# A change to a kernel

A Trainium2 kernel in raw Bass. Each change is traced through the code before it is run; then its result is given, and at the end why.

## The inputs

The reference program's inputs, by name, type and shape:

~~~text
x: float32 [50000, 128]
src: int32 [50000]
dst: int32 [50000]
edge_type_3: int32 [50000]
edge_type_8: int32 [50000]
L0_gnn_Wq: float32 [256, 128]
L0_gnn_bq: float32 [256]
L0_gnn_Wk: float32 [256, 128]
L0_gnn_bk: float32 [256]
L0_gnn_Wv: float32 [256, 128]
L0_gnn_bv: float32 [256]
L0_gnn_edge_emb: float32 [3, 256]
L0_gnn_Wo: float32 [128, 256]
L0_gnn_bo: float32 [128]
L1_gnn_weight: float32 [8, 128, 128]
L1_gnn_self_loop_weight: float32 [128, 128]
L1_gnn_bias: float32 [128]
~~~

## The kernel

This version passes the check below. Parts that the changes do not touch are left out, as marked.

~~~python
import concourse.bass as bass
from concourse import mybir
from contextlib import ExitStack
F32 = mybir.dt.float32
I32 = mybir.dt.int32
ALU = mybir.AluOpType
ACT = mybir.ActivationFunctionType
AX = mybir.AxisListType
P = 128
D = 128
H = 8
DH = 32
# ... lines 13 to 15 left out
T3 = 3
R = 8
J = 4
BF16 = mybir.dt.bfloat16
NT = 7
NB = -(-E // (P * J))
COLS = NB * J
ROWS = NB * P * J
EG = 4
G = P // EG
TOK = EG * H
# ... lines 27 to 30 left out
def is_past(b, k):
    return not isinstance(b, int) or b >= k
def exists(b, n=NB):
    return not isinstance(b, int) or 0 <= b < n
def counts(eng, *values):
    return [v if isinstance(v, int) else eng.to_reg(v) for v in values]
def build(nc, x, src, dst, et3, et8, wqT, bqR, wkT, bkR, wvT, bvR, embT, woT, bo, wrel, wself, bias1, out):
# ... lines 38 to 42 left out
    with ctx:
        def sb(name, shape, dt=F32):
            return ctx.enter_context(nc.sbuf_tensor(name, shape, dt))
        def sem(name):
            return ctx.enter_context(nc.semaphore(name))
        ident = sb("ident", [P, P])
# ... lines 49 to 56 left out
        part_f = sb("part_f", [P, 1])
        minus_half = sb("minus_half", [P, 2 * NT])
        zeros = sb("zeros", [P, D])
        wq = sb("wq", [P, HID])
# ... lines 61 to 66 stand in the diff
        b_rows = sb("b_rows", [BR, 3, 2 * P], BF16)
        head_cols = sb("head_cols", [BR, 4, P], BF16)
        head_no = sb("head_no", [P, 4, P], I32)
        TR = SPLIT * T3
        bo3 = sb("bo3", [TR, D])
        type_f = sb("type_f", [TR, 1, D])
        type_out = sb("type_out", [TR, 1, D], BF16)
        split_part = sb("split_part", [BR, 3, 2 * P], BF16)
        split_rest = sb("split_rest", [BR, 3, 2 * P])
        split_mask = sb("split_mask", [BR, SPLIT + 1])
        type_of_row = sb("type_of_row", [P, 1])
        w_rel = sb("w_rel", [P, R, D])
        w_self = sb("w_self", [P, D])
        b_self = sb("b_self", [P, D])
        raw = sb("raw", [P, 4, COLS], I32)
        gather_idx = sb("gather_idx", [P, NB, 2 * J], I32)
# ... lines 83 to 88 left out
        g_idx = sb("g_idx", [P, 2 * J], I32)
# ... lines 90 to 94 left out
        hg = sb("hg", [P, 2 * J, D])
        hTs = sb("hTs", [P, J * P])
        hTd = sb("hTd", [P, J * P])
# ... lines 98 to 100 left out
        own_sc = sb("own_sc", [P, G * TOK])
        sc = sb("sc", [P, G, H])
        mx = sb("mx", [P, G])
        cen = sb("cen", [P, G, H])
        ex = sb("ex", [P, G, H])
        den = sb("den", [P, G])
# ... lines 107 to 116 stand in the diff
        edge_p2 = sb("edge_p2", [P, 3 * J], BF16)
        same = sb("same", [P, J, P])
        same_b = sb("same_b", [P, J, P])
        earlier = sb("earlier", [P, J, P])
# ... lines 121 to 125 left out
        type_hot = sb("type_hot", [TR, J * P], BF16)
        out_e = sb("out_e", [P, J, D])
        summed = sb("summed", [P, J, D])
# ... lines 129 to 131 left out
        psum = pb("psum", [P, 8 * 512])
        ps_a = psum[:, 0:1024]
        ps_b = psum[:, 1024:2048]
        ps_c = psum[:, 2048:3072]
        ps_d = psum[:, 3072:3584]
        ps_e = psum[:, 3584:4096]
# ... lines 138 to 141 left out
        loaded = sem("loaded")
        pads_ready = sem("pads_ready")
        const_pool = sem("const_pool")
        const_ready = sem("const_ready")
        tables_ready = sem("tables_ready")
        type_psum = sem("type_psum")
        x1_set = sem("x1_set")
# ... lines 149 to 155 stand in the diff
        hTd_ready = sem("hTd_ready")
        q_psum = sem("q_psum")
        k_psum = sem("k_psum")
# ... lines 159 to 162 left out
        v_ready = sem("v_ready")
        s_psum = sem("s_psum")
        soft = sem("soft")
# ... lines 166 to 174 stand in the diff
        same_ready = sem("same_ready")
        hot_ready = sem("hot_ready")
# ... lines 177 to 180 left out
        sidx_ready = sem("sidx_ready")
        o_psum = sem("o_psum")
        o_ready = sem("o_ready")
        sum_psum = sem("sum_psum")
        sum_ready = sem("sum_ready")
        added = sem("added")
        class NodeSems:
            def __init__(self, name):
                self.loaded = [sem(f"{name}_loaded{u}") for u in range(4)]
# ... lines 190 to 223 left out
        sum2 = sem("sum2")
# ... lines 225 to 236 left out
        r_T = [hTs, hTd]
        r_edge = [edge_f, edge_f2]
        r_parts = [edge_p, edge_p2]
        r_same = [same, same_b]
# ... lines 241 to 254 stand in the diff
        def _(sp):
            def node_rows(t, n):
                return t[bass.ds(n * (P * NT), P * NT), :].rearrange("(p k) d -> p k d", k=NT)
            sp.wait_ge(pads_ready, 1)
            sp.dma_start(x1[N:N + P, :], zeros[:]).then_inc(x1_set, 16)
            sp.dma_start(x1[N + P:ROWS, :], zeros[0:ROWS - N - P, :]).then_inc(x1_set, 16)
            def load_x(n, u):
# ... lines 262 to 265 left out
                if isinstance(n, int) and n == NN - 1:
# ... lines 267 to 269 left out
                    sp.dma_start(n_x[u][0:TAIL], x[n * P * NT:n * P * NT + TAIL * NT, :].rearrange(
                        "(p k) d -> p k d", k=NT)).then_inc(first.loaded[u], 16)
                else:
                    sp.dma_start(n_x[u], node_rows(x, n)).then_inc(first.loaded[u], 16)
# ... lines 274 to 281 left out
            def first_body(n, u):
# ... lines 283 to 285 left out
                if exists(n - 2, NN):
                    sp.wait_ge(first.loaded[(u + 2) % 4], arrived)
# ... lines 288 to 292 left out
            with sp.Fori(4, NN - 7, 4) as n:
                for u in range(4):
# ... lines 295 to 312 stand in the diff
                    if is_past(n, 4):
                        sp.wait_ge(second.h, free)
                    sp.dma_start(n_x[u], node_rows(x1, n)).then_inc(second.loaded[u], 16)
# ... lines 316 to 356 left out
        def _(pool):
# ... lines 358 to 363 left out
            nc.gpsimd.memset(minus_half[:], -0.5).then_inc(const_pool, 1)
            nc.gpsimd.iota(head_no[:], [[1, 4], [0, P]], base=0, channel_multiplier=0).then_inc(const_pool, 1)
            pool.wait_ge(const_pool, CONSTS)
# ... lines 367 to 386 left out
            nc.gpsimd.memset(flat(a_blk), 0.0).then_inc(blocks_zero, 1)
            def gather(b, slots):
# ... lines 389 to 401 stand in the diff
                if is_past(b, 1) or j > 0:
                    pool.wait_ge(added, before)
                nc.gpsimd.indirect_dma_start(
# ... lines 405 to 436 stand in the diff
                nc.gpsimd.indirect_dma_start(
                    hg[:, J * u + j, :], None, h2,
                    bass.IndirectOffsetOnAxis(ap=g_idx[:, J * u + j:J * u + j + 1], axis=0)
                ).then_inc(gathered2[u], 16)
            def gather2_may_start(b, u):
                now, before = counts(pool, b + 1, b - 1)
                pool.wait_ge(const_pool, CONSTS)
                pool.wait_ge(g2idx, now)
                if is_past(b, 2):
                    pool.wait_ge(rT_psum, before)
            def scatter2(b, u, j):
                before, = counts(pool, 16 * (J * b + j))
                pool.wait_ge(const_pool, CONSTS)
                if is_past(b, 1) or j > 0:
                    pool.wait_ge(added2, before)
                nc.gpsimd.indirect_dma_start(
                    agg, bass.IndirectOffsetOnAxis(ap=r_idx[u][:, j:j + 1], axis=0),
                    r_sum[u][:, j, :], None, compute_op=ALU.add).then_inc(added2, 16)
            def body2(b, u):
# ... lines 456 to 484 stand in the diff
            def then(ins):
                prep_n[0] += 1
                ins.then_inc(prep, 1)
                dve.wait_ge(prep, prep_n[0])
            nc.vector.memset(zeros[:], 0.0)
            dve.wait_ge(const_pool, CONSTS)
# ... lines 491 to 494 left out
            nc.vector.tensor_scalar(ident[:], col_less_row[:], 0.0, None, ALU.is_equal).then_inc(pads_ready, 1)
# ... lines 496 to 499 left out
            nc.vector.tensor_tensor(head_cols[:], edge_of_row[0:BR, 0:1].unsqueeze(2).to_broadcast([BR, 4, P]),
                                    head_no[0:BR], ALU.is_equal).then_inc(const_ready, 1)
            def node_moments(s, n, u):
                v = u % 2
                dve.wait_ge(s.loaded[u], 16 * (n // 4 + 1) if isinstance(n, int) else n * 4 + 16 - 4 * u)
# ... lines 505 to 531 left out
            dve.wait_ge(loaded, 16 * LOADS)
            def by_batch(t):
                return t.rearrange("p (b j) -> p b j", j=J)
            for s in range(2):
# ... lines 536 to 541 left out
                then(nc.vector.tensor_copy(tab[:, :, 2 * J:3 * J], by_batch(raw[:, 2 + s, :])))
                parts = (src_parts, dst_parts)[s]
                nc.vector.tensor_copy(parts[:, :, 2 * J:3 * J], by_batch(raw[:, 2 + s, :]))
                then(nc.vector.tensor_scalar(key_bits[:], raw[:, s, :], 255, None, ALU.bitwise_and))
                nc.vector.tensor_tensor(parts[:, :, 0:J], key, by_batch(key_bits[:]), ALU.subtract)
                then(nc.vector.tensor_copy(parts[:, :, J:2 * J], by_batch(key_bits[:])))
            def masks(rows):
                n = rows // SPLIT
                then(nc.vector.tensor_scalar(split_mask[0:rows, 3:4], part_f[0:rows], float(n), None, ALU.is_ge))
                then(nc.vector.tensor_scalar(split_mask[0:rows, 2:3], part_f[0:rows], float(2 * n), None, ALU.is_ge))
                then(nc.vector.tensor_tensor(split_mask[0:rows, 1:2], split_mask[0:rows, 3:4], split_mask[0:rows, 2:3],
                                             ALU.subtract))
                then(nc.vector.tensor_scalar(split_mask[0:rows, 0:1], part_f[0:rows], float(n), None, ALU.is_lt))
            def split(full, parts, rows, part, rest):
                then(nc.vector.tensor_copy(part, full))
                then(nc.vector.tensor_scalar(parts, part, split_mask[0:rows, 0:1], None, ALU.mult))
                last = full
                for n in (1, 2):
                    then(nc.vector.tensor_tensor(rest, last, part, ALU.subtract))
                    then(nc.vector.tensor_copy(part, rest))
                    then(nc.vector.scalar_tensor_tensor(parts, part, split_mask[0:rows, n:n + 1], parts,
                                                        ALU.mult, ALU.add))
                    last = rest
            masks(BR)
            split(b_in[:], b_rows[:], BR, split_part[:], split_rest[:])
            masks(TR)
            then(nc.vector.tensor_tensor(type_of_row[0:TR], split_mask[0:TR, 3:4], split_mask[0:TR, 2:3], ALU.add))
            then(nc.vector.scalar_tensor_tensor(type_of_row[0:TR], type_of_row[0:TR], -float(T3), part_f[0:TR],
                                                ALU.mult, ALU.add))
            dve.wait_ge(type_psum, 1)
            then(nc.vector.tensor_tensor(type_f[:, 0, :], ps_d[0:TR, 0:D], bo3[:], ALU.add))
            split(type_f[:], type_out[:], TR, split_part[0:TR, 0:1, 0:D], split_rest[0:TR, 0:1, 0:D])
# ... lines 574 to 580 stand in the diff
                sv = ps_a[:].rearrange("p (n e) -> p n e", e=EG)
                ov = own_sc[:].rearrange("p (n e) -> p n e", e=EG)
                own = own_edge[:].unsqueeze(1).to_broadcast([P, G * H, EG])
                dve.wait_ge(s_psum, b + 1)
                nc.vector.tensor_tensor(ov, sv, own, ALU.mult).then_inc(soft, 1)
            def softmax(b):
                ov = own_sc[:].rearrange("p (n e) -> p n e", e=EG)
                av = a_tok[:].rearrange("p (n e) -> p n e", e=EG)
                own = own_edge[:].unsqueeze(1).to_broadcast([P, G * H, EG])
                dve.wait_ge(soft, 8 * b + 1)
                nc.vector.tensor_reduce(sc[:].rearrange("p g h -> p (g h)"), ov, AX.X, ALU.add).then_inc(soft, 1)
                dve.wait_ge(soft, 8 * b + 2)
                nc.vector.tensor_reduce(mx[:], sc[:], AX.X, ALU.max).then_inc(soft, 1)
                dve.wait_ge(soft, 8 * b + 3)
# ... lines 595 to 600 stand in the diff
                nc.vector.reciprocal(rden[:], den[:]).then_inc(soft, 1)
                dve.wait_ge(soft, 8 * b + 6)
                nc.vector.tensor_tensor(pr[:], ex[:], rden[:].unsqueeze(2).to_broadcast([P, G, H]), ALU.mult
                                        ).then_inc(soft, 1)
                dve.wait_ge(soft, 8 * b + 7)
                nc.vector.tensor_tensor(av, pr[:].rearrange("p g h -> p (g h)").unsqueeze(2).to_broadcast([P, G * H, EG]),
                                        own, ALU.mult).then_inc(soft, 1)
            def turn_values(b):
                dve.wait_ge(v_ready, b + 1)
                if is_past(b, 1):
                    dve.wait_ge(m_psum, b)
# ... lines 612 to 621 stand in the diff
                    dve.wait_ge(key_kept, b)
                nc.vector.tensor_copy(edge_p[:], src_parts[:, bass.ds(b, 1), :].rearrange("p b j -> p (b j)")
                                      ).then_inc(parts_ready, 1)
                nc.vector.tensor_copy(edge_f[:], src_tab[:, bass.ds(b, 1), :].rearrange("p b j -> p (b j)")
                                      ).then_inc(edge_ready, 1)
            def repeats(b):
                dve.wait_ge(edge_ready, b + 1)
                dve.wait_ge(rows_psum, b + 1)
                if is_past(b, 1):
                    dve.wait_ge(sum_psum, b)
                nc.vector.tensor_tensor(same[:], ps_a[:, 0:512].rearrange("p (j e) -> p j e", j=J),
                                        edge_f[:, 0:J].unsqueeze(2).to_broadcast([P, J, P]), ALU.is_equal
                                        ).then_inc(same_ready, 1)
                if is_past(b, 1):
                    dve.wait_ge(o_psum, b)
                nc.vector.tensor_scalar(type_hot[:], ps_a[0:TR, 512:1024], type_of_row[0:TR], None, ALU.is_equal
                                        ).then_inc(hot_ready, 1)
                dve.wait_ge(same_ready, b + 1)
                nc.vector.tensor_tensor(earlier[:], same[:], lower[:].unsqueeze(1).to_broadcast([P, J, P]), ALU.mult
                                        ).then_inc(earlier_ready, 1)
                dve.wait_ge(earlier_ready, b + 1)
                nc.vector.tensor_reduce(count[:], earlier[:], AX.X, ALU.add).then_inc(count_ready, 1)
                dve.wait_ge(count_ready, b + 1)
                nc.vector.scalar_tensor_tensor(moved[:], count[:], 0.0, edge_f[:, J:2 * J], ALU.is_gt, ALU.mult
                                               ).then_inc(moved_ready, 1)
                dve.wait_ge(moved_ready, b + 1)
                nc.vector.tensor_tensor(s_keys[:, bass.ds(b, 1), :].rearrange("p b j -> p (b j)"), moved[:],
                                        edge_f[:, 0:J], ALU.add).then_inc(key_kept, 1)
            def scatter_rows(b):
                dve.wait_ge(key_kept, b + 1)
                if is_past(b, 1):
                    dve.wait_ge(added, 16 * J * b)
# ... lines 654 to 680 stand in the diff
                if is_past(n, 2):
                    dve.wait_ge(nself_out[v], n * 8 - 8 * v)
                nc.vector.tensor_tensor(n_out[v], n_self_ps(v), b_self[:].unsqueeze(1).to_broadcast([P, NT, D]),
                                        ALU.add).then_inc(nself, 1)
# ... lines 685 to 782 left out
            def fin(n, u, parts):
# ... lines 784 to 786 left out
                nc.vector.scalar_tensor_tensor(f_out[u][0:parts], f_agg[u][0:parts], 0.0, f_x[u][0:parts],
                                               ALU.max, ALU.add).then_inc(fin_done, 1)
# ... lines 789 to 796 left out
        def _(act):
            act.wait_ge(pads_ready, 1)
            whole = E // COLS
            for i, t in enumerate((src, dst, et3, et8)):
                full = t[0:whole * COLS].rearrange("(p c) -> p c", c=COLS)
                act.dma_start(raw[0:112, i, :], full[0:112, :]).then_inc(loaded, 16)
                act.dma_start(raw[112:whole, i, :], full[112:whole, :]).then_inc(loaded, 16)
                act.dma_start(raw[whole:whole + 1, i, 0:E - whole * COLS],
                              t[whole * COLS:E].rearrange("(a c) -> a c", a=1)).then_inc(loaded, 16)
            act.dma_start(wq[:], wqT).then_inc(loaded, 16)
# ... lines 807 to 812 stand in the diff
            act.dma_start(w_self[:], wself).then_inc(loaded, 16)
            act.dma_start(b_self[:], bias1.rearrange("(a d) -> a d", a=1).to_broadcast([P, D])).then_inc(loaded, 16)
            for n, b in enumerate((bqR, bkR, bvR)):
                act.dma_start(b_in[:, n, :], b).then_inc(loaded, 16)
# ... lines 817 to 827 left out
            with act.Fori(4, NN - 3, 4) as n:
                for u in range(4):
                    normalise(first, n + u, u)
            def tile_sums(b):
# ... lines 832 to 864 stand in the diff
                    act.wait_ge(vT_ready, b)
                nc.scalar.copy(by_group(v_tok), by_head(ps_c[:])).then_inc(v_ready, 1)
            def edge_out(b):
                act.wait_ge(o_psum, b + 1)
                if is_past(b, 1):
# ... lines 870 to 897 stand in the diff
            def node_body(n, u):
                v = u % 2
# ... lines 900 to 903 left out
                if exists(n - 1, NN):
# ... lines 905 to 907 left out
                    nc.scalar.copy(n_T[1 - v][:, 0:NT * P], n_T_ps(1 - v)).then_inc(nT_ready, 1)
# ... lines 909 to 914 left out
            def rel_turned(b, u):
# ... lines 916 to 918 left out
                nc.scalar.copy(r_T[u][:], ps_d[:]).then_inc(rT_ready, 1)
            def rel_sums(b, u):
# ... lines 921 to 927 stand in the diff
                if exists(b + 1):
                    rel_turned(b + 1, 1 - u)
# ... lines 930 to 938 left out
        def _(pe):
            pe.wait_ge(loaded, 16 * LOADS)
            pe.wait_ge(const_ready, 1)
            for a in range(2):
# ... lines 943 to 962 stand in the diff
                    for h in range(4 * half, 4 * half + 4):
                        for s in range(4):
# ... lines 965 to 976 stand in the diff
                    pe.wait_ge(v_ready, b)
                projection(ps_c, 0, wq, lambda j: hTs[:, P * j:P * (j + 1)], q_psum)
            def values(b):
                turned = hTd[:].rearrange("d (j n c e) -> d c n j e", j=J, c=4, e=EG)
# ... lines 981 to 992 stand in the diff
                    last = nc.tensor.matmul(ps_a[TOK * c:TOK * (c + 1), P * (g // 4):P * (g // 4 + 1)],
                                            q_tok[:, TOK * g:TOK * (g + 1)],
                                            k_blk[:, g].rearrange("p j t -> p (j t)"), start=True, stop=True)
                last.then_inc(s_psum, 1)
# ... lines 997 to 1003 stand in the diff
                    last = nc.tensor.matmul(ps_b[DH * j:DH * (j + 1), P * g8:P * (g8 + 1)],
                                            vT[:, TOK * n:TOK * (n + 1)],
                                            a_blk[:, n].rearrange("p c t -> p (c t)"), start=True, stop=True)
                last.then_inc(m_psum, 1)
            def key_rows(dest, parts, j):
                for k in range(2):
                    last = nc.tensor.matmul(dest, parts[:, J * k + j:J * k + j + 1].to_broadcast([P, P]), ident_b[:],
                                            start=(k == 0), stop=(k == 1))
# ... lines 1012 to 1019 stand in the diff
                    key_rows(ps_a[:, P * j:P * (j + 1)], edge_p, j)
                    last = nc.tensor.matmul(ps_a[:, 512 + P * j:512 + P * (j + 1)],
                                            edge_p[:, 2 * J + j:2 * J + j + 1].to_broadcast([P, P]), ident_b[:],
# ... lines 1023 to 1068 stand in the diff
            def node_body(n, u):
                v = u % 2
                if exists(n, NN):
# ... lines 1072 to 1074 left out
                    for k in range(NT):
                        last = nc.tensor.transpose(n_T_ps(v)[:, P * k:P * (k + 1)], n_h[v][:, k, :], ident[:])
                    last.then_inc(nT_psum, 1)
                if exists(n - 1, NN):
# ... lines 1079 to 1081 left out
                    for k in range(NT):
                        last = nc.tensor.matmul(n_self_ps(1 - v)[:, k, :], n_T[1 - v][:, P * k:P * (k + 1)], w_self[:],
                                                start=True, stop=True)
                    last.then_inc(nself_psum, 1)
# ... lines 1086 to 1091 left out
            def rel_turn(b, u):
# ... lines 1093 to 1095 left out
                for j in range(J):
                    last = nc.tensor.transpose(ps_d[:, P * j:P * (j + 1)], hg[:, J * u + j, :], ident[:])
                last.then_inc(rT_psum, 1)
            def rel_rows(b, u):
# ... lines 1100 to 1102 left out
                for j in range(J):
                    last = key_rows(ps_e[:, P * j:P * (j + 1)], r_parts[u], j)
                last.then_inc(rows2_psum, 1)
            def rel_products(b, u, js):
                if 0 in js:
                    pe.wait_ge(rT_ready, b + 1)
                for j in js:
# ... lines 1110 to 1112 left out
                    for a in range(2):
                        last = nc.tensor.matmul(y[:, 512 * a:512 * (a + 1)], r_T[u][:, P * j:P * (j + 1)],
# ... lines 1115 to 1117 left out
            def rel_sums(b, u):
# ... lines 1119 to 1122 left out
                for j in range(J):
                    last = nc.tensor.matmul(ps_c[:, P * j:P * (j + 1)], r_same[u][:, j, :], r_sel[u][:, j, :],
# ... lines 1125 to 1145 left out
def kernel(**inputs):
# ... lines 1147 to 1150 left out
    def turned(name):
        return np.ascontiguousarray(np.asarray(inputs[name]).T)
# ... lines 1153 to 1173 left out
~~~

## The check

Each version is built for the chip and then run in the instruction-level simulator with its race detector on. The run must end, and the outputs must be finite and agree with the reference within bounds. A version can fail by a data race, a semaphore race, a deadlock, NaN or inf, wrong values, a read of memory that it has not written, or a refusal by the build. The simulator fills memory that was never written with NaN and refuses most reads of bytes that still belong to an earlier tile.

## Change 1, to the kernel above

~~~diff
--- before.py
+++ after.py
@@ -61,6 +61,7 @@
         wk = sb("wk", [P, HID])
         wv = sb("wv", [P, HID])
         wo = sb("wo", [P, 2, D])
+        wo_strips = sb("wo_strips", [P, H, D])
         emb = sb("emb", [P, 2, SPLIT * T3])
         BR = SPLIT * 4
         b_in = sb("b_in", [BR, 3, 2 * P])
@@ -107,10 +108,11 @@
         rden = sb("rden", [P, G])
         pr = sb("pr", [P, G, H])
         a_tok = sb("a_tok", [P, G * TOK])
+        a_turned = sb("a_turned", [P, G, TOK])
         a_blk = sb("a_blk", [P, G, 4, TOK])
         vT = sb("vT", [P, G * TOK])
         m_strip = sb("m_strip", [P, H, P])
-        m_dense = sb("m_dense", [P, 2, J, P])
+        summed_b = sb("summed_b", [P, J, D])
         edge_f = sb("edge_f", [P, 3 * J])
         edge_f2 = sb("edge_f2", [P, 3 * J])
         edge_p = sb("edge_p", [P, 3 * J], BF16)
@@ -149,7 +151,8 @@
         prep = sem("prep")
         block = ctx.enter_context(nc.Block())
         gidx_ready = sem("gidx_ready")
-        gathered = sem("gathered")
+        gathered_s = sem("gathered_s")
+        gathered_d = sem("gathered_d")
         hT_psum_s = sem("hT_psum_s")
         hT_psum_d = sem("hT_psum_d")
         hTs_ready = sem("hTs_ready")
@@ -166,9 +169,9 @@
         ex_ready = sem("ex_ready")
         vT_ready = sem("vT_ready")
         aT_ready = sem("aT_ready")
+        a_blocked = sem("a_blocked")
         m_psum = sem("m_psum")
         m_ready = sem("m_ready")
-        m_moved = sem("m_moved")
         edge_ready = sem("edge_ready")
         parts_ready = sem("parts_ready")
         rows_psum = sem("rows_psum")
@@ -241,14 +244,14 @@
         r_sel = [out_e, out_b]
         r_idx = [s_idx, s_idx_b]
         r_key = [mx[:, 0:J], den[:, 0:J]]
-        r_sum = [summed[:], m_dense[:, 0]]
+        r_sum = [summed, summed_b]
         r_picked = [own_sc, a_tok, q_tok, v_tok]
         f_x = [piece(big[0], J * u, J) for u in range(2)]
         f_agg = [piece(big[0], J * (2 + u), J) for u in range(2)]
         f_out = [piece(big[1], J * u, J) for u in range(2)]
         TAIL = (N - (NN - 1) * P * NT) // NT
         TAIL_ROWS = N - (NN - 1) * P * NT - TAIL * NT
-        LOADS = 24
+        LOADS = 28
         PREP_STEPS = 35
         CONSTS = 8
         @block.sync
@@ -295,18 +298,6 @@
                     first_body(n + u, u)
             for n in range(NN - 4, NN + 2):
                 first_body(n, n % 4)
-            def move_messages(b):
-                now, = counts(sp, b + 1)
-                if is_past(b, 1):
-                    sp.wait_ge(o_psum, b)
-                sp.wait_ge(m_ready, now)
-                for j in range(J):
-                    for q in range(4):
-                        sp.dma_start(m_dense[DH * q:DH * (q + 1), :, j, :],
-                                     m_strip[DH * j:DH * (j + 1), q::4, :]).then_inc(m_moved, 16)
-            move_messages(0)
-            with sp.Fori(1, NB) as b:
-                move_messages(b)
             def node_body(n, u):
                 free, normal, summed_up = counts(sp, NT * (n - 3), NT * (n - 1), n - 3)
                 if exists(n, NN):
@@ -389,13 +380,19 @@
                 for s in slots:
                     nc.gpsimd.indirect_dma_start(
                         hg[:, s, :], None, h1,
-                        bass.IndirectOffsetOnAxis(ap=g_idx[:, s:s + 1], axis=0)).then_inc(gathered, 16)
-            def gather_may_start(b):
+                        bass.IndirectOffsetOnAxis(ap=g_idx[:, s:s + 1], axis=0)
+                    ).then_inc(gathered_s if s < J else gathered_d, 16)
+            def targets_may_be_gathered(b):
                 now, before = counts(pool, b + 1, b)
                 pool.wait_ge(const_pool, CONSTS)
                 pool.wait_ge(gidx_ready, now)
                 if is_past(b, 1):
                     pool.wait_ge(hT_psum_d, before)
+            def sources_may_be_gathered(b):
+                before, = counts(pool, b)
+                pool.wait_ge(const_pool, CONSTS)
+                if is_past(b, 1):
+                    pool.wait_ge(hT_psum_s, before)
             def scatter(b, j):
                 before, = counts(pool, 16 * (J * b + j))
                 pool.wait_ge(const_pool, CONSTS)
@@ -405,32 +402,38 @@
                     x1, bass.IndirectOffsetOnAxis(ap=s_idx[:, j:j + 1], axis=0),
                     summed[:, j, :], None, compute_op=ALU.add).then_inc(added, 16)
             def body(i):
-                add, fetch = exists(i - 3), exists(i + 2)
+                add, fetch = exists(i - 2), exists(i + 2)
+                if fetch:
+                    targets_may_be_gathered(i + 2)
+                    gather(i + 2, (J, J + 1))
                 if add:
-                    pool.wait_ge(sum_ready, i - 2)
-                    pool.wait_ge(sidx_ready, i - 2)
-                    scatter(i - 3, 0)
-                    scatter(i - 3, 1)
+                    pool.wait_ge(sum_ready, i - 1)
+                    pool.wait_ge(sidx_ready, i - 1)
+                    scatter(i - 2, 0)
                 if fetch:
-                    gather_may_start(i + 2)
+                    gather(i + 2, (J + 2, J + 3))
+                if add:
+                    scatter(i - 2, 1)
+                if fetch:
+                    sources_may_be_gathered(i + 2)
                     gather(i + 2, (0, 1))
                 if add:
-                    scatter(i - 3, 2)
+                    scatter(i - 2, 2)
                 if fetch:
                     gather(i + 2, (2, 3))
                 if add:
-                    scatter(i - 3, 3)
-                if fetch:
-                    gather(i + 2, (4, 5, 6, 7))
+                    scatter(i - 2, 3)
             for b in range(2):
-                gather_may_start(b)
-                gather(b, range(2 * J))
-            for i in range(3):
+                targets_may_be_gathered(b)
+                gather(b, range(J, 2 * J))
+                sources_may_be_gathered(b)
+                gather(b, range(J))
+            pool.wait_ge(x1_set, 32)
+            for i in range(2):
                 body(i)
-            pool.wait_ge(x1_set, 32)
-            with pool.Fori(3, NB - 2) as i:
+            with pool.Fori(2, NB - 2) as i:
                 body(i)
-            for i in range(NB - 2, NB + 3):
+            for i in range(NB - 2, NB + 2):
                 body(i)
             node_scales(second)
             def gather2(b, u, j):
@@ -456,29 +459,29 @@
                 pool.wait_ge(sum2, b + 1)
                 pool.wait_ge(sidx2, b + 1)
                 scatter2(b, u, 0)
-                if exists(b + 2):
-                    gather2_may_start(b + 2, u)
-                    gather2(b + 2, u, 0)
+                if exists(b + 3):
+                    gather2_may_start(b + 3, 1 - u)
+                    gather2(b + 3, 1 - u, 0)
                 scatter2(b, u, 1)
-                if exists(b + 2):
-                    gather2(b + 2, u, 1)
-                    gather2(b + 2, u, 2)
+                if exists(b + 3):
+                    gather2(b + 3, 1 - u, 1)
+                    gather2(b + 3, 1 - u, 2)
                 scatter2(b, u, 2)
-                if exists(b + 2):
-                    gather2(b + 2, u, 3)
+                if exists(b + 3):
+                    gather2(b + 3, 1 - u, 3)
                 scatter2(b, u, 3)
             for u in range(2):
                 pool.wait_ge(second.h_out[u], 16 * (NN // 2))
                 pool.wait_ge(nself_out[u], 16 * (NN // 2))
-            for u in range(2):
-                gather2_may_start(u, u)
+            for b in range(3):
+                gather2_may_start(b, b % 2)
                 for j in range(J):
-                    gather2(u, u, j)
-            with pool.Fori(0, NB - 3, 2) as b:
+                    gather2(b, b % 2, j)
+            with pool.Fori(0, NB - 5, 2) as b:
                 for u in range(2):
                     body2(b + u, u)
-            for u in range(2):
-                body2(NB - 2 + u, u)
+            for b in range(NB - 4, NB):
+                body2(b, b % 2)
         @block.vector
         def _(dve):
             prep_n = [0]
@@ -574,7 +577,8 @@
             assert prep_n[0] == PREP_STEPS
             def gather_rows(b):
                 if is_past(b, 1):
-                    dve.wait_ge(gathered, 16 * 2 * J * b)
+                    dve.wait_ge(gathered_s, 16 * J * b)
+                    dve.wait_ge(gathered_d, 16 * J * b)
                 nc.vector.tensor_copy(g_idx[:], gather_idx[:, bass.ds(b, 1), :].rearrange("p b j -> p (b j)")
                                       ).then_inc(gidx_ready, 1)
             def scores_first(b):
@@ -595,6 +599,8 @@
                 nc.vector.tensor_tensor(cen[:], sc[:], mx[:].unsqueeze(2).to_broadcast([P, G, H]), ALU.subtract
                                         ).then_inc(soft, 1)
                 turn_values(b)
+                if exists(b - 2):
+                    scatter_rows(b - 2)
                 dve.wait_ge(ex_ready, b + 1)
                 nc.vector.tensor_reduce(den[:], ex[:], AX.X, ALU.add).then_inc(soft, 1)
                 dve.wait_ge(soft, 8 * b + 5)
@@ -612,10 +618,9 @@
                 nc.vector.transpose(vT[:], v_tok[:]).then_inc(vT_ready, 1)
             def turn_attention(b):
                 dve.wait_ge(soft, 8 * (b + 1))
-                for c in range(4):
-                    s = slice(TOK * c, TOK * (c + 1))
-                    nc.vector.transpose(a_blk[s, :, c, :], a_tok[s, :].rearrange("p (n t) -> p n t", t=TOK)
-                                        ).then_inc(aT_ready, 1)
+                if is_past(b, 1):
+                    dve.wait_ge(a_blocked, 4 * b)
+                nc.vector.transpose(a_turned[:].rearrange("p n t -> p (n t)"), a_tok[:]).then_inc(aT_ready, 1)
             def stage_edges(b):
                 if is_past(b, 1):
                     dve.wait_ge(rows_psum, b)
@@ -654,27 +659,27 @@
                 nc.vector.tensor_copy(s_idx[:], s_keys[:, bass.ds(b, 1), :].rearrange("p b j -> p (b j)")
                                       ).then_inc(sidx_ready, 1)
             def body(i):
-                if exists(i - 3):
-                    scatter_rows(i - 3)
-                if exists(i - 2):
-                    stage_edges(i - 2)
+                if exists(i - 1):
+                    stage_edges(i - 1)
                 if exists(i):
                     scores_first(i)
                 if exists(i + 2):
                     gather_rows(i + 2)
                 if exists(i):
                     softmax(i)
-                if exists(i - 2):
-                    repeats(i - 2)
+                elif exists(i - 2):
+                    scatter_rows(i - 2)
                 if exists(i):
                     turn_attention(i)
+                if exists(i - 1):
+                    repeats(i - 1)
             gather_rows(0)
             gather_rows(1)
-            for i in range(3):
+            for i in range(2):
                 body(i)
-            with dve.Fori(3, NB - 2) as i:
+            with dve.Fori(2, NB - 2) as i:
                 body(i)
-            for i in range(NB - 2, NB + 3):
+            for i in range(NB - 2, NB + 2):
                 body(i)
             def node_self(n, v):
                 dve.wait_ge(nself_psum, n + 1)
@@ -807,6 +812,8 @@
             act.dma_start(wk[:], wkT).then_inc(loaded, 16)
             act.dma_start(wv[:], wvT).then_inc(loaded, 16)
             act.dma_start(wo[:], woT.rearrange("(a p) o -> p a o", p=P)).then_inc(loaded, 16)
+            for j in range(J):
+                act.dma_start(wo_strips[DH * j:DH * (j + 1)], woT.rearrange("(h d) o -> d h o", d=DH)).then_inc(loaded, 16)
             act.dma_start(emb[:], embT.rearrange("(a p) t -> p a t", p=P)).then_inc(loaded, 16)
             act.dma_start(bo3[:], bo.rearrange("(a d) -> a d", a=1).to_broadcast([TR, D])).then_inc(loaded, 16)
             act.dma_start(w_rel[:], wrel.rearrange("r d o -> d r o")).then_inc(loaded, 16)
@@ -832,33 +839,44 @@
                 act.wait_ge(sum_psum, b + 1)
                 if is_past(b, 1):
                     act.wait_ge(added, 16 * J * b)
-                nc.scalar.copy(summed[:].rearrange("p j d -> p (j d)"), ps_e[:]).then_inc(sum_ready, 1)
+                nc.scalar.copy(summed[:].rearrange("p j d -> p (j d)"), ps_d[:]).then_inc(sum_ready, 1)
             def exponent(b):
                 act.wait_ge(soft, 8 * b + 4)
                 nc.scalar.activation(ex[:], cen[:], ACT.Exp, scale=SCALE).then_inc(ex_ready, 1)
             def messages(b):
                 act.wait_ge(m_psum, b + 1)
                 if is_past(b, 1):
-                    act.wait_ge(m_moved, 256 * b)
+                    act.wait_ge(o_psum, b)
                 nc.scalar.copy(m_strip[:].rearrange("p h (g e) -> p h g e", e=EG),
                                ps_b[:].rearrange("p (g h e) -> p h g e", h=H, e=EG)).then_inc(m_ready, 1)
-            def turned(b):
+            def turned_targets(b):
+                act.wait_ge(hT_psum_d, b + 1)
+                nc.scalar.copy(hTd[:], ps_e[:]).then_inc(hTd_ready, 1)
+            def turned_sources(b):
                 act.wait_ge(hT_psum_s, b + 1)
                 nc.scalar.copy(hTs[:], ps_d[:]).then_inc(hTs_ready, 1)
-                act.wait_ge(hT_psum_d, b + 1)
-                nc.scalar.copy(hTd[:], ps_e[:]).then_inc(hTd_ready, 1)
+            def attention_blocks(b):
+                act.wait_ge(aT_ready, b + 1)
+                if is_past(b, 1):
+                    act.wait_ge(m_psum, b)
+                for c in range(4):
+                    s = slice(TOK * c, TOK * (c + 1))
+                    nc.scalar.copy(a_blk[s, :, c, :], a_turned[s]).then_inc(a_blocked, 1)
             def by_group(t):
                 return t[:].rearrange("p (n h e) -> p n h e", h=H, e=EG)
             def by_head(t):
                 return t.rearrange("p (h n e) -> p n h e", h=H, e=EG)
             def keys_and_queries(b):
                 act.wait_ge(k_psum, b + 1)
-                for j in range(J):
+                def keys(j):
                     s = slice(DH * j, DH * (j + 1))
                     nc.scalar.copy(k_blk[s, :, j, :].rearrange("p n (h e) -> p n h e", h=H), by_head(ps_b[s, :])
                                    ).then_inc(k_ready, 1)
+                for j in range(J - 1):
+                    keys(j)
                 act.wait_ge(q_psum, b + 1)
                 nc.scalar.copy(by_group(q_tok), by_head(ps_c[:])).then_inc(q_ready, 1)
+                keys(J - 1)
             def values(b):
                 act.wait_ge(v_psum, b + 1)
                 if is_past(b, 1):
@@ -870,28 +888,31 @@
                     act.wait_ge(sum_psum, b)
                 nc.scalar.copy(out_e[:].rearrange("p j d -> p (j d)"), ps_d[:]).then_inc(o_ready, 1)
             def body(i):
-                if exists(i + 1):
-                    turned(i + 1)
+                if exists(i - 1):
+                    attention_blocks(i - 1)
+                if exists(i - 2):
+                    edge_out(i - 2)
                 if exists(i):
                     exponent(i)
                 if exists(i - 1):
                     messages(i - 1)
                 if exists(i + 1):
-                    keys_and_queries(i + 1)
-                if exists(i - 2):
-                    edge_out(i - 2)
-                if exists(i + 1):
-                    values(i + 1)
+                    turned_targets(i + 1)
                 if exists(i - 2):
                     tile_sums(i - 2)
+                if exists(i + 1):
+                    turned_sources(i + 1)
+                    keys_and_queries(i + 1)
+                    values(i + 1)
             act.wait_ge(blocks_zero, 2)
             act.wait_ge(loaded, 16 * LOADS)
-            turned(0)
+            turned_targets(0)
+            turned_sources(0)
             keys_and_queries(0)
             values(0)
-            for i in range(3):
+            for i in range(2):
                 body(i)
-            with act.Fori(3, NB - 1) as i:
+            with act.Fori(2, NB - 1) as i:
                 body(i)
             for i in range(NB - 1, NB + 2):
                 body(i)
@@ -921,7 +942,7 @@
                 act.wait_ge(sum2_psum, b + 1)
                 if is_past(b, 2):
                     act.wait_ge(added2, 16 * J * (b - 1))
-                nc.scalar.copy(r_sum[u].rearrange("p j d -> p (j d)"), ps_c[:, 0:512]).then_inc(sum2, 1)
+                nc.scalar.copy(r_sum[u][:].rearrange("p j d -> p (j d)"), ps_c[:, 0:512]).then_inc(sum2, 1)
             def rel_body(b, u):
                 if exists(b - 1):
                     rel_sums(b - 1, 1 - u)
@@ -943,20 +964,24 @@
                 last = nc.tensor.matmul(ps_d[0:TR, 0:D], emb[:, a, :], wo[:, a, :], start=(a == 0), stop=(a == 1))
             last.then_inc(type_psum, 1)
             pe.wait_ge(prep, PREP_STEPS)
-            def turn(b):
-                pe.wait_ge(gathered, 16 * 2 * J * (b + 1))
-                if is_past(b, 4):
-                    pe.wait_ge(o_ready, b - 3)
+            def turn_targets(b):
+                pe.wait_ge(gathered_d, 16 * J * (b + 1))
+                if is_past(b, 1):
+                    pe.wait_ge(hTd_ready, b)
+                for j in range(J):
+                    last = nc.tensor.transpose(ps_e[:, P * j:P * (j + 1)], hg[:, J + j, :], ident[:])
+                last.then_inc(hT_psum_d, 1)
+            def turn_sources(b):
+                pe.wait_ge(gathered_s, 16 * J * (b + 1))
+                if is_past(b, 3):
+                    pe.wait_ge(sum_ready, b - 2)
+                elif is_past(b, 1):
+                    pe.wait_ge(hTs_ready, b)
                 for j in range(J):
                     last = nc.tensor.transpose(ps_d[:, P * j:P * (j + 1)], hg[:, j, :], ident[:])
                 last.then_inc(hT_psum_s, 1)
-                if is_past(b, 4):
-                    pe.wait_ge(sum_ready, b - 3)
-                for j in range(J):
-                    last = nc.tensor.transpose(ps_e[:, P * j:P * (j + 1)], hg[:, J + j, :], ident[:])
-                last.then_inc(hT_psum_d, 1)
-            def projection(dest, n, w, cols, done):
-                for half in range(2):
+            def projection(dest, n, w, cols, done=None, halves=(0, 1)):
+                for half in halves:
                     bank = slice(512 * half, 512 * (half + 1))
                     nc.tensor.matmul(dest[:, bank], b_rows[:, n, P * half:P * (half + 1)],
                                      head_cols[:].rearrange("p h c -> p (h c)"), start=True, stop=False)
@@ -965,12 +990,15 @@
                             last = nc.tensor.matmul(dest[DH * s:DH * (s + 1), P * h:P * (h + 1)],
                                                     w[:, DH * h:DH * (h + 1)], cols(s),
                                                     start=False, stop=(h % 4 == 3))
-                last.then_inc(done, 1)
+                if done is not None:
+                    last.then_inc(done, 1)
             def keys(b):
                 pe.wait_ge(hTd_ready, b + 1)
                 if is_past(b, 2):
                     pe.wait_ge(m_ready, b - 1)
-                projection(ps_b, 1, wk, lambda j: hTd[:, P * j:P * (j + 1)], k_psum)
+                projection(ps_b, 1, wk, lambda j: hTd[:, P * j:P * (j + 1)], halves=(0,))
+                turn_sources(b)
+                projection(ps_b, 1, wk, lambda j: hTd[:, P * j:P * (j + 1)], k_psum, halves=(1,))
             def queries(b):
                 pe.wait_ge(hTs_ready, b + 1)
                 if is_past(b, 1):
@@ -981,12 +1009,12 @@
                 pe.wait_ge(q_ready, b + 1)
                 projection(ps_c, 2, wv, lambda c: turned[:, c], v_psum)
             def scores(b):
-                now, before = counts(pe, b + 1, b - 2)
+                now, before = counts(pe, b + 1, b - 1)
                 all_k, = counts(pe, J * (b + 1))
                 pe.wait_ge(const_ready, 1)
                 pe.wait_ge(k_ready, all_k)
                 pe.wait_ge(q_ready, now)
-                if is_past(b, 3):
+                if is_past(b, 2):
                     pe.wait_ge(hot_ready, before)
                 for g in range(G):
                     c = g % 4
@@ -997,7 +1025,7 @@
             def messages(b):
                 turned_all, now = counts(pe, 4 * (b + 1), b + 1)
                 pe.wait_ge(const_ready, 1)
-                pe.wait_ge(aT_ready, turned_all)
+                pe.wait_ge(a_blocked, turned_all)
                 pe.wait_ge(vT_ready, now)
                 for n in range(G):
                     g8, j = n // J, n % J
@@ -1012,8 +1040,8 @@
                 return last
             def rows(b):
                 pe.wait_ge(parts_ready, b + 1)
-                if exists(b + 2):
-                    pe.wait_ge(soft, 8 * (b + 2) + 1)
+                if exists(b + 1):
+                    pe.wait_ge(soft, 8 * (b + 1) + 1)
                 elif is_past(b, 1):
                     pe.wait_ge(hot_ready, b)
                 for j in range(J):
@@ -1023,46 +1051,51 @@
                                             start=True, stop=True)
                 last.then_inc(rows_psum, 1)
             def edge_out(b):
-                pe.wait_ge(m_moved, 256 * (b + 1))
+                pe.wait_ge(m_ready, b + 1)
                 pe.wait_ge(hot_ready, b + 1)
+                if exists(b + 2):
+                    pe.wait_ge(hTs_ready, b + 3)
+                for h in range(H):
+                    for j in range(J):
+                        strip = slice(DH * j, DH * (j + 1))
+                        nc.tensor.matmul(ps_d[:, P * j:P * (j + 1)], m_strip[strip, h, :], wo_strips[strip, h, :],
+                                         start=(h == 0), stop=False, tile_position=(DH * j, 0))
                 for j in range(J):
-                    o = ps_d[:, P * j:P * (j + 1)]
-                    nc.tensor.matmul(o, m_dense[:, 0, j, :], wo[:, 0, :], start=True, stop=False)
-                    nc.tensor.matmul(o, m_dense[:, 1, j, :], wo[:, 1, :], start=False, stop=False)
-                    last = nc.tensor.matmul(o, type_hot[:, P * j:P * (j + 1)], type_out[:], start=False, stop=True)
+                    last = nc.tensor.matmul(ps_d[:, P * j:P * (j + 1)], type_hot[:, P * j:P * (j + 1)], type_out[:],
+                                            start=False, stop=True)
                 last.then_inc(o_psum, 1)
             def tile_sums(b):
                 pe.wait_ge(o_ready, b + 1)
                 pe.wait_ge(same_ready, b + 1)
                 for j in range(J):
-                    last = nc.tensor.matmul(ps_e[:, P * j:P * (j + 1)], same[:, j, :], out_e[:, j, :],
+                    last = nc.tensor.matmul(ps_d[:, P * j:P * (j + 1)], same[:, j, :], out_e[:, j, :],
                                             start=True, stop=True)
                 last.then_inc(sum_psum, 1)
             def body(i):
                 if exists(i):
                     scores(i)
-                if exists(i + 1):
-                    turn(i + 1)
+                if exists(i - 2):
+                    edge_out(i - 2)
                 if exists(i - 1):
                     messages(i - 1)
+                if exists(i + 1):
+                    turn_targets(i + 1)
                 if exists(i - 2):
-                    rows(i - 2)
+                    tile_sums(i - 2)
                 if exists(i + 1):
                     keys(i + 1)
                     queries(i + 1)
-                if exists(i - 2):
-                    edge_out(i - 2)
+                if exists(i - 1):
+                    rows(i - 1)
                 if exists(i + 1):
                     values(i + 1)
-                if exists(i - 2):
-                    tile_sums(i - 2)
-            turn(0)
+            turn_targets(0)
             keys(0)
             queries(0)
             values(0)
-            for i in range(3):
+            for i in range(2):
                 body(i)
-            with pe.Fori(3, NB - 1) as i:
+            with pe.Fori(2, NB - 1) as i:
                 body(i)
             for i in range(NB - 1, NB + 2):
                 body(i)
~~~

### Trace

1. Hunks in order.
   - `wo_strips` [128,8,128] (4096 B), `a_turned` [128,32,32] (4096 B) and `summed_b` (2048 B) are new; `m_dense` (4096 B) is gone.
   - `gathered` splits into `gathered_s` and `gathered_d`; `a_blocked` is new; `m_moved` is gone.
   - `r_sum` uses `summed_b`; `LOADS` goes from 24 to 28; the sync queue loses `move_messages`.
   - Pool: gathers of targets and sources have separate guards, the scatter lag is 2, and layer 2 prefetches three batches.
   - Vector: `gather_rows` waits on two semaphores, `scatter_rows` moves into `softmax`, and `turn_attention` writes `a_turned`.
   - Scalar: four `wo_strips` loads, `attention_blocks`, a split turn, `tile_sums` from `ps_d`, and a new body order.
   - Tensor: `turn_targets` in `ps_e`, `turn_sources` in `ps_d`, `projection` by halves, `edge_out` from strips, `tile_sums` in `ps_d`, and a new body order.

2. Loads and space. Four DMAs into `wo_strips[DH * j:DH * (j + 1)]`, each [32,8,128], match `woT.rearrange("(h d) o -> d h o", d=DH)`. 24 + 4 = 28 = `LOADS`, and the tensor queue waits for all of them. Growth is 6144 B per partition; the total cannot be formed.

3. Operand content of the new `edge_out`. Previously `m_dense[32q+d, a, j, e]` was `m_strip[32j+d, 4a+q, e]`, multiplied by `woT` row 128a+32q+d, which equals 32(4a+q)+d. Now `m_strip[strip, h, :]` meets `wo_strips[strip, h, :]`, which is row 32h+d. The mathematical sum over h and d is the same. Both operands start at partition 32j, agreeing with `tile_position=(DH * j, 0)`.

4. Attention path. Does a writer of `a_turned` or `a_blk` overtake a reader? The vector transpose for b waits `a_blocked` 4b, so the four copies of b-1 are finished. The copies for b wait `aT_ready` b+1 and `m_psum` b, so the matmuls of b-1 are finished. `messages` on the tensor queue waits `a_blocked` 4(b+1). For b=0: 0 copies needed, then 4. Each link is closed.

5. `m_strip` without the DMA. Scalar `messages(b)` waits `o_psum` b, which is `edge_out(b-1)` complete. The reader waits `m_ready` b+1. This closes both directions.

6. `ps_d` has three users. In body(i):
   - `edge_out(i-2)` waits `hTs_ready` i+1, so batch i's sources were copied out.
   - `tile_sums(i-2)` waits `o_ready` i-1, so the edge output was copied out.
   - `turn_sources(i+1)` waits `sum_ready` i-1, so the sums were copied out.
   At i=2 the values are 3, 1, 1. In the tail, i=NB, `exists(b + 2)` is false for the plain-int b=NB-2; the preceding user is then `tile_sums(NB-3)`. Is its copy awaited? No turn follows it directly in that body: `turn_sources(NB)` does not exist. But `hot_ready` NB-1 was counted from `repeats(NB-2)` in vector body(NB-1), which does not itself imply the copy.

7. Following that question: in body(NB-1), i+1 = NB does not exist, so after `tile_sums(NB-3)` come only `rows(NB-2)`. In body(NB), `edge_out(NB-2)` needs `m_ready` NB-1. Scalar `messages(NB-2)` runs in its body(NB-1), before `tile_sums(NB-3)` in the same body. So `m_ready` does not cover the copy of `ps_d`. Next on the tensor queue in body(NB-1): no `scores(NB)`; and `rows(NB-2)` waits `soft` 8(NB-1)+1. The next wait is `hot_ready` NB-1. `repeats(NB-2)` stands in vector body(NB-1) after `softmax(NB-1)`, which includes `scatter_rows(NB-3)`; that waits `key_kept` and `added` for NB-4 only. None of these names `sum_ready` NB-2. Scalar `tile_sums(NB-3)` stands after `messages(NB-2)` and `exponent(NB-1)`. So `softmax(NB-1)` and `repeats(NB-2)` do not need it: a scalar read of `ps_d` by `tile_sums(NB-3)` and the tensor write by `edge_out(NB-2)` have no printed order. Does `attention_blocks(NB-1)` order them? It stands in scalar body(NB) after `tile_sums(NB-3)`, but `edge_out(NB-2)` precedes tensor `messages(NB-1)`, which is the waiter on `a_blocked`. No closing line exists, so a PSUM race exists there at the tail.

8. Same question at the last trip, i=NB+1: `edge_out(NB-1)` after `tile_sums(NB-2)`. `m_ready` NB comes from scalar `messages(NB-1)` in body(NB), again before scalar `tile_sums(NB-2)`. `hot_ready` NB comes from `repeats(NB-1)` in vector body(NB), which waits `sum_psum` NB-1 but not the copy. The same gap: the write may begin while the copy waits or reads. `repeats(NB-1)` starts only after `sum_psum`, as does the copy, so the two chains run side by side and nothing orders them.

9. Accumulation inside `edge_out`. All four outputs lie in `ps_d` = columns 3072:3584, one 2 KiB bank, all quadrants. The loop is h outside, j inside, with `start=(h == 0)`. At h=0, j=0 clears the bank and writes columns 0:128; j=1 clears the whole bank again, then j=2, j=3. The Trainium skill's PSUM page states that a starting matmul clears the bits of the whole bank, so only columns 384:512 stay marked. At h=1, j=0 then overwrites columns 0:128, losing head 0; j=1 and j=2 likewise. Three of four tiles lose head 0 in every batch, on every schedule. The old loop finished each j before the next start, so it lost nothing. `projection` starts each bank once over all 512 columns, so it does not share this.

10. Row tiles. The four matmuls of one h are K=32 tiles at rows 0, 32, 64, 96, writing the same bank and quadrants. The Trainium skill's PSUM page says different row tiles may not access one bank at the same time, and no wait separates them. Whether the detector reports same-engine pairs is not shown.

11. Remaining places. Vector's `gather_rows(i+2)` waits both gather counts for i+2 batches, so `g_idx` is free; Pool's source gathers wait `hT_psum_s`. Ordering of bodies shows no cycle: tensor body(i) needs only `attention_blocks(i-1)`, `edge_out` and `messages` of scalar body(i) in that order. Layer 2's three-deep prefetch waits `rT_psum` b+2 and `g2idx` b+4; the vector lines producing it are left out.

12. Weighing. The cleared bits are certain on every batch and on a chip yield finite values lacking head 0 for three tiles in four. The tail ordering of `ps_d` and the row-tile overlap are races that a detector might report earlier: the tail one depends on how the detector sees the late bodies, and the row-tile one on its treatment of one engine. The certain fault ranks first, so the forecast is finite but wrong values, with a bank conflict as the main alternative.

Verdict before the run: it gives wrong values (chance of passing: 5 in 100).

### Result

The version failed with a data race.

~~~text
PsumBankConflict: PSUM bank conflict (core 0): PE WRITE(psum) and the earlier PE WRITE(psum) both use PSUM bank 6, partitions 0-31, and nothing orders them: the earlier instruction is PE instruction #473 and engine PE is only synchronized with PE instructions through #406. PSUM collision: two Tensor Engine matmuls from different row tiles (stationary operands at SBUF partitions 0 and 32, tiling mode 32x128) write the same PSUM bank quadrant (partitions 0-127 and 0-127) without ordering. The PE array runs different row tiles of one tiling mode concurrently; on trn2 this is NRT error 1004 (PSUM_COLLISION) at 4 or more fp32 columns per matmul and silently wrong sums at 1-2 columns.
Prior Instruction I-3288 :  PE Matmult wait:S[hTs_ready]>=R[PE_tmp_3243] out=[dt.float32@psum_set+3072:[[4096, 128], [1, 128]]] in=[dt.float32@wo_strips_set:[[1024, 32], [1, 128]], dt.float32@m_strip_set:[[1024, 32], [1, 128]]] start_tensor_calc=True stop_tensor_calc=False tile_size=(32, 128) tile_position=(0, 0) 
Current Instruction I-3289 :  PE Matmult out=[dt.float32@psum_set+3200:[[4096, 128], [1, 128]]] in=[dt.float32@wo_strips_set+32768:[[1024, 32], [1, 128]], dt.float32@m_strip_set+32768:[[1024, 32], [1, 128]]] start_tensor_calc=True stop_tensor_calc=False tile_size=(32, 128) tile_position=(32, 0) 
~~~

## Trying a fix

Step 10 found it: I-3288 and I-3289 are h=0, j=0 and j=1, stationary partitions 0 and 32, in bank 6 (`ps_d`). Semaphore waits must separate row tiles. The patch also mends step 9 by finishing each j first, and steps 7 and 8 by awaiting `sum_ready`.

~~~diff
--- before.py
+++ after.py
@@ -173,4 +173,5 @@
         m_psum = sem("m_psum")
         m_ready = sem("m_ready")
+        strip_done = sem("strip_done")
         edge_ready = sem("edge_ready")
         parts_ready = sem("parts_ready")
@@ -1056,12 +1057,19 @@
                 if exists(b + 2):
                     pe.wait_ge(hTs_ready, b + 3)
-                for h in range(H):
-                    for j in range(J):
-                        strip = slice(DH * j, DH * (j + 1))
-                        nc.tensor.matmul(ps_d[:, P * j:P * (j + 1)], m_strip[strip, h, :], wo_strips[strip, h, :],
-                                         start=(h == 0), stop=False, tile_position=(DH * j, 0))
+                elif is_past(b, 1):
+                    pe.wait_ge(sum_ready, b)
                 for j in range(J):
+                    strip = slice(DH * j, DH * (j + 1))
+                    if j > 0:
+                        pe.wait_ge(strip_done, b * 7 + 2 * j)
+                    for h in range(H):
+                        last = nc.tensor.matmul(ps_d[:, P * j:P * (j + 1)], m_strip[strip, h, :], wo_strips[strip, h, :],
+                                                start=(h == 0), stop=False, tile_position=(DH * j, 0))
+                    last.then_inc(strip_done, 1)
+                    pe.wait_ge(strip_done, b * 7 + (2 * j + 1))
                     last = nc.tensor.matmul(ps_d[:, P * j:P * (j + 1)], type_hot[:, P * j:P * (j + 1)], type_out[:],
                                             start=False, stop=True)
+                    if j < J - 1:
+                        last.then_inc(strip_done, 1)
                 last.then_inc(o_psum, 1)
             def tile_sums(b):
~~~

Each batch adds four strip and three type increments, seven in all, so every wait names the matmul just before it and no two row tiles meet in bank 6. A later start clears only the bits of finished tiles. At the tail `sum_ready` b counts the copy of `tile_sums(b-1)`, which needs nothing later from the tensor queue. The risks are one more semaphore and the left-out lines behind the layer 2 prefetch, which this failure may have hidden. Chance of passing: 77 in 100.

The patched version passed the check.

The run confirms that the build takes the seven counted increments per batch and the extra semaphore; the patched version was not run on a chip. The patch cures the fault and keeps `wo_strips`. It gives up the overlap of the four strip tiles. "Semaphore waits must separate row tiles" is too strong, since different banks would too. Neither the regrouping by j nor the `sum_ready` wait was tested alone.

## Why change 1 failed

The rule comes from the message and agrees with the Trainium skill's PSUM page: matmuls of different row tiles of one tiling mode may not write one bank and quadrant at the same time, whichever columns they write. Before the change each message matmul contracted `m_dense` over all 128 partitions, so no two of them used different row tiles. A chip would be harmed: each matmul here writes 128 fp32 columns, and the page gives error 1004 from 4 up.

The trace in hindsight. Step 10 had the fault but left it open with "Whether the detector reports same-engine pairs is not shown", and step 12 ranked it below wrong values. The PSUM page lists two TensorE writes from different row tiles as raising `PSUM_COLLISION`, and the check names data races. The pair stands at the first two matmuls of every `edge_out`, before any output is compared, so it should have come first.

Step 9 agrees with the PSUM page, but no run reached that comparison with the old loop, so the loss of head 0 is not shown by a run. The patched version lacks it, finishing each j before the next start.

The tail gap of steps 7 and 8 also follows from the printed waits, and no run showed it. The patched version closes it by waiting for `sum_ready` b. In step 7 only `added` is for NB-4: `scatter_rows(NB-3)` waits `key_kept` NB-2, which comes from `repeats(NB-3)`. The gap stands all the same.

Step 11 is false where it says that tensor body(i) "needs only" three parts of scalar body(i). `keys(i + 1)` also waits `hTd_ready` i+2 from `turned_targets(i + 1)`, `turn_sources(i + 1)` waits `sum_ready` i-1 from `tile_sums(i - 2)`, `queries(i + 1)` waits `hTs_ready` i+2 from `turned_sources(i + 1)`, and `values(i + 1)` waits `q_ready` i+2 from `keys_and_queries(i + 1)`. The failure does not turn on this.

To carry over. When a TensorE contraction is cut into row tiles at partitions 0, 32, 64 and 96, check that tiles issued without a wait or an explicit drain between them write different PSUM banks, or different quadrants of one; disjoint columns of one bank and quadrant do not separate them. Rank such a pair above a wrong-value fault that shows only when outputs are compared.
